# A change to a kernel

A Trainium2 kernel in raw Bass. Each change is traced through the code before it is run; then its result is given, and at the end why.

## The inputs

From the reference program:

~~~python
kernel_name = 'mk_adaln_d1_jaxref_r4_f8030c'
_drawn_inputs = setup_inputs
def setup_inputs(seed: int=0):
    np.random.seed(seed)
    _w = jnp.asarray
    def _L0_attn_setup():
        import jax, jax.numpy as jnp
        import numpy as np
        BATCH, SEQ, D_MODEL, D_STATE = (4, 1024, 512, 256)
        key = jax.random.key(seed)
        kx, kb, kc = jax.random.split(key, 3)
        x = jax.random.normal(kx, (BATCH, SEQ, D_MODEL), dtype=jnp.float32)
        B = jax.random.normal(kb, (D_STATE, D_MODEL), dtype=jnp.float32) * 0.01
        C = jax.random.normal(kc, (D_MODEL, D_STATE), dtype=jnp.float32) * 0.01
        D = jnp.zeros((D_MODEL,), dtype=jnp.float32)
        return {'x': x, 'B': B, 'C': C, 'D': D}
    _L0_attn_in = _L0_attn_setup()
    def _L0_ffn_setup():
        import jax, jax.numpy as jnp
        import numpy as np
        E = 8
        K = 2
        DIM = 512
        INTER = 352
        N_SHARED = 2
        STD = 0.02
        key = jax.random.key(seed)
        ks = jax.random.split(key, 9)
        B, S = (2, 512)
        return {'x': jax.random.normal(ks[0], (B, S, DIM), dtype=jnp.float32), 'gate_w': jax.random.normal(ks[1], (E, DIM), dtype=jnp.float32) * STD, 'router_bias': jnp.zeros((E,), dtype=jnp.float32), 'W1': jax.random.normal(ks[2], (E, DIM, INTER), dtype=jnp.float32) * STD, 'W3': jax.random.normal(ks[3], (E, DIM, INTER), dtype=jnp.float32) * STD, 'W2': jax.random.normal(ks[4], (E, INTER, DIM), dtype=jnp.float32) * STD, 'sw1': jax.random.normal(ks[5], (N_SHARED * INTER, DIM), dtype=jnp.float32) * STD, 'sw3': jax.random.normal(ks[6], (N_SHARED * INTER, DIM), dtype=jnp.float32) * STD, 'sw2': jax.random.normal(ks[7], (DIM, N_SHARED * INTER), dtype=jnp.float32) * STD}
    _L0_ffn_in = _L0_ffn_setup()
    _L0_c = _w((lambda *s: np.random.randn(*s).astype(np.float32) * 0.05)(1, 512))
    _L0_wmod = _w((lambda *s: np.random.randn(*s).astype(np.float32) * 0.05)(512, 6 * 512) * 512 ** (-0.5))
    _d = {'L0_attn_x': _L0_attn_in['x'], 'L0_attn_B': _L0_attn_in['B'], 'L0_attn_C': _L0_attn_in['C'], 'L0_attn_D': _L0_attn_in['D'], 'L0_ffn_gate_w': _L0_ffn_in['gate_w'], 'L0_ffn_router_bias': _L0_ffn_in['router_bias'], 'L0_ffn_W1': _L0_ffn_in['W1'], 'L0_ffn_W3': _L0_ffn_in['W3'], 'L0_ffn_W2': _L0_ffn_in['W2'], 'L0_ffn_sw1': _L0_ffn_in['sw1'], 'L0_ffn_sw3': _L0_ffn_in['sw3'], 'L0_ffn_sw2': _L0_ffn_in['sw2'], 'L0_c': _L0_c, 'L0_wmod': _L0_wmod}
    _x0 = _d['L0_attn_x']
    _d['L0_attn_x'] = jax.random.normal(jax.random.fold_in(jax.random.key(seed), 1), (1, 2048, 512), dtype=_x0.dtype)
    del _x0
    return _d
def setup_inputs(seed=0):
    import zlib
    import numpy as np
    out = dict(_drawn_inputs(seed))
    spreads = {'L0_attn_D': (0.0, 0.325), 'L0_ffn_router_bias': (0.0, 0.8)}
    factors = {'L0_attn_B': 6.532,
     'L0_attn_C': 6.521,
     'L0_ffn_gate_w': 8.0,
     'L0_ffn_W1': 7.96,
     'L0_ffn_W3': 7.806,
     'L0_ffn_W2': 7.794,
     'L0_ffn_sw1': 3.999,
     'L0_ffn_sw3': 3.911,
     'L0_ffn_sw2': 3.904}
    for name, (base, spread) in spreads.items():
        noise = np.random.default_rng([zlib.crc32(name.encode()), seed]).standard_normal(out[name].shape)
        drawn = base * np.exp(spread * noise) if base else spread * noise
        out[name] = jnp.asarray(drawn.astype(out[name].dtype))
    for name, factor in factors.items():
        out[name] = (out[name] * factor).astype(out[name].dtype)
    return out
~~~

## The kernel

This version passes the check below. Parts that the changes do not touch are left out, as marked.

~~~python
from contextlib import ExitStack
import concourse.bass as bass
from concourse import mybir
F32 = mybir.dt.float32
F32R = mybir.dt.float32r
BF16 = mybir.dt.bfloat16
I32 = mybir.dt.int32
U32 = mybir.dt.uint32
ALU = mybir.AluOpType
ACT = mybir.ActivationFunctionType
AX = mybir.AxisListType
P = 128
T, D, N, F, E = 2048, 512, 256, 352, 8
KD, KN = D // P, N // P
NT = T // P
NP = NT // 2
KF = -(-F // P)
FP = KF * P
UP = 2 * F
WSZ = KD * UP + KF * D
WDN = KD * UP
PIECES = [(0, WDN // 2), (WDN // 2, WDN), (WDN, WSZ)]
NW = len(PIECES)
SMAX = 2 * T // P + E
SMIN = 2 * T // P
# ... lines 26 to 31 stand in the diff
_sizes = [("ident", P), ("tri", P), ("ones", P), ("io", 2 * E), ("io8", 2 * E), ("eoff", E),
          ("steps", SMAX), ("thr", NT), ("even", SMAX // 2), ("jseq", E + 2), ("jseq0", E + 2),
# ... lines 34 to 41 left out
TB_ORDER = TB_NEED + SMAX + 1
# ... lines 43 to 46 left out
TB_PAR = TB_ITERS + 2
TBW = TB_PAR + E + 4
def build(nc, x, ccol, wmod, bt, ct, dvec, gwt, rb, w_all, consts, out):
    hs = nc.dram_tensor("hs_rows", (T, D), F32, kind="Internal").ap()
    xs = nc.dram_tensor("xs_rows", (E * R + P, D), F32, kind="Internal").ap()
    ys = nc.dram_tensor("ys_rows", (SMAX * P, D), F32, kind="Internal").ap()
    with ExitStack() as ctx:
        def sb(name, shape, dt=F32):
            return ctx.enter_context(nc.sbuf_tensor(name, shape, dt))
        def sem(name):
            return ctx.enter_context(nc.semaphore(name))
        bank = [ctx.enter_context(nc.psum_tensor(f"bank{i}", [P, 512], F32)) for i in range(8)]
        cst = sb("cst", [P, CW])
        def const(name):
            return cst[:, COL[name][0]:COL[name][1]]
        ident = const("ident")
# ... lines 63 to 70 stand in the diff
        bhi = sb("bhi", [P, KD, N], F32R)
        blo = sb("blo", [P, KD, N], F32R)
        chi = sb("chi", [P, KN, D], F32R)
        clo = sb("clo", [P, KN, D], F32R)
        gw = sb("gw", [P, KD, E])
        rbias = sb("rbias", [P, E])
        cols = sb("cols", [P, 2, KD])
        bsa = sb("bsa", [P, KN])
        c_in = sb("c_in", [P, KD])
        sil = sb("sil", [P, KD])
# ... lines 81 to 91 left out
        xtf = sb("xtf", [P, 2, D])
# ... lines 93 to 96 left out
        ve1 = sb("ve1", [P, 2])
        ve2 = sb("ve2", [P, 2])
# ... lines 99 to 104 stand in the diff
        rc = sb("rc", [P, 2, E])
        rm = sb("rm", [P, 2])
# ... lines 107 to 109 left out
        idx4 = [sb(f"idx4{b}", [P, 4], U32) for b in range(2)]
        sw = sb("sw", [P, 2, NT])
        den = sb("den", [P, NT])
        wts = sb("wts", [P, NT, 2])
        pos = sb("pos", [P, NT, 2])
# ... lines 115 to 127 left out
        xah, xal = sb("xah", [P, 2, D], F32R), sb("xal", [P, 2, D], F32R)
        xbh = thi[:, :, :].rearrange("p a b -> p (a b)").rearrange("p (b d) -> p b d", b=2)
        xbl = tlo[:, :, :].rearrange("p a b -> p (a b)").rearrange("p (b d) -> p b d", b=2)
        s1 = sb("s1", [P, F])
# ... lines 132 to 137 stand in the diff
        fbuf = mods[:, 2, :]
        btr = xtf[:, :, :].rearrange("p b d -> p (b d)").rearrange("p (k n) -> p k n", k=KD)
# ... lines 140 to 142 left out
        ring = [x_all[:, NT // 2 + r * KD:NT // 2 + (r + 1) * KD, :] for r in range(2)] + [
            raw[:, r * KD * D:(r + 1) * KD * D].rearrange("p (k n) -> p k n", k=KD) for r in range(2)]
        l_small = sem("l_small")
        l_gate = sem("l_gate")
# ... lines 147 to 149 left out
        l_w0 = [sem(f"l_w0{k}") for k in range(NW)]
        s_w0 = sem("s_w0")
# ... lines 152 to 158 left out
        s_ga, s_gb = sem("s_ga"), sem("s_gb")
# ... lines 160 to 171 left out
        s_tlo = sem("s_tlo")
# ... lines 173 to 176 left out
        s_xa, s_xb, s_xd = sem("s_xa"), sem("s_xb"), sem("s_xd")
        s_at = sem("s_at")
        s_x1 = sem("s_x1")
        s_u = sem("s_u")
        s_h2 = sem("s_h2")
        s_nat = sem("s_nat")
# ... lines 183 to 188 stand in the diff
        s_fa = sem("s_fa")
        s_scat = sem("s_scat")
# ... lines 191 to 193 left out
        w_hi, w_raw, w_ready = [sem(f"w_hi{k}") for k in range(NW)], sem("w_raw"), sem("w_ready")
        q = {}
        for sec in "ASC":
            for n in ("xt", "xhi", "xlo", "up", "silu", "g", "gt", "ghi", "glo", "dn", "y", "idx"):
                q[sec, n] = sem(f"{n}_{sec}")
            q[sec, "xin"] = [sem(f"xin{j}_{sec}") for j in range(2)]
            q[sec, "ydma"] = [sem(f"ydma{j}_{sec}") for j in range(2)]
# ... lines 201 to 204 left out
        def iterations(eng, body, first=0):
            for it in range(first, 5):
                body(it, it, it)
            with eng.Fori(5, NP) as it:
                body(it, 5, NP - 1)
            for it in range(NP, NP + 4):
                body(it, it, it)
        at = [0]
        def value(eng, v):
            if isinstance(v, int):
                return v
            at[0] += 1
# ... lines 217 to 228 stand in the diff
                n = eng.value_load(ti[0:1, TB_N + e:TB_N + e + 1], min_val=0, max_val=T)
                eng.dma_start(xs[bass.ds(n + e * R, P), :], zrow[:, :]).then_inc(done, 16)
# ... lines 231 to 246 left out
        def _(sp):
# ... lines 248 to 262 left out
            sp.dma_start(dbc, dvec.to_broadcast([P, D])).then_inc(l_attn, 16)
# ... lines 264 to 267 left out
            for k, (a, b) in enumerate(PIECES):
                sp.dma_start(raw[:, a:b], w_all[SHARED_A * P:(SHARED_A + 1) * P, a:b]).then_inc(l_w0[k], 16)
            tiles(1)
            sp.dma_start(gw[:, :, :], gwt).then_inc(l_gate, 16)
            sp.dma_start(rbias[:, :], rb.to_broadcast([P, E])).then_inc(l_gate, 16)
            sp.wait_ge(pchain, 3)
            sp.dma_start(ys[SMIN * P:, :].rearrange("(s p) d -> p s d", p=P),
                         zrow[:, :].unsqueeze(1).to_broadcast([P, SMAX - SMIN, D])).then_inc(s_pad, 16)
            sp.dma_start(xs[E * R:, :], zrow[:, :]).then_inc(s_pad, 16)
            sp.wait_ge(s_mod, 6)
# ... lines 278 to 293 stand in the diff
                    sp.dma_start(hs[bass.ds(p * 2 * P, 2 * P), :].rearrange("(b p) d -> p b d", p=P),
                                 h2[:, :, :]).then_inc(s_nat, 16)
# ... lines 296 to 298 left out
            def load(src, j, row):
                sp.dma_start(xin[:, j, :], src[bass.ds(row, P), :]).then_inc(q["S", "xin"][j], 16)
# ... lines 301 to 303 left out
            sp.wait_ge(s_scat, 64 * NP)
# ... lines 305 to 312 left out
            def next_b(i, j):
                row = row_of(i * 2 + (j + 3))
# ... lines 315 to 353 left out
            for j in range(2):
                sp.wait_ge(q["C", "ydma"][j], 16 * NP)
        @block.gpsimd
        def _(pool):
# ... lines 358 to 361 left out
            def fetch(row, off, slot_free):
# ... lines 363 to 369 stand in the diff
                for k in pieces:
                    a, b = PIECES[k]
                    pool.wait_ge(pchain, 3)
# ... lines 373 to 380 stand in the diff
                    pool.wait_ge(s_t, p * 2 + 2)
                    if lo > 1:
                        pool.wait_ge(s_xd, p)
# ... lines 384 to 390 left out
                    pool.tensor_tensor(xp, xp, tmpa[:, :, :], ALU.add).then_inc(s_xd, 1)
            def body(it, lo, hi):
# ... lines 393 to 410 left out
                    with_d(it, lo, hi)
# ... lines 412 to 441 stand in the diff
            pool.wait_ge(s_ga, 1)
# ... lines 443 to 461 left out
            with pool.Fori(3, jend) as n:
                row = table(n + (TB_ORDER - 1), 0, E)
                fin = table(n + (TB_FIN - 2), 1, SMAX)
                off = table(n + (TB_PAR), 0, WSZ)
# ... lines 466 to 473 left out
            def gather(i, j, first):
                known, used = value(pool, i * 4 + (2 * j + 2)), None if first else value(pool, i * 2 + (j - 1))
# ... lines 476 to 485 left out
            with pool.Fori(1, NP) as i:
# ... lines 487 to 489 left out
        def _(act):
            def hidden(p, j, lo):
                n = p * 2 + (j + 1)
# ... lines 493 to 499 stand in the diff
                act.activation(gth[:, :], bank[4 + j][:, 0:FP], ACT.Copy).then_inc(q["A", "ghi"], 1)
# ... lines 501 to 507 stand in the diff
                    act.wait_ge(s_tT, p + 1)
                    if lo > 1:
                        act.wait_ge(s_stp, p)
                    for j in range(2):
                        act.activation(thi[:, :, j * P:j * P + P],
                                       bank[2 + j][:, :].rearrange("p (k m) -> p k m", k=KD),
                                       ACT.Copy).then_inc(s_thi, 1)
# ... lines 515 to 517 left out
                if live(3, lo, hi):
                    p = it - 3
# ... lines 520 to 535 stand in the diff
                    act.wait_ge(s_stp, p + 1)
# ... lines 537 to 547 left out
                    act.activation(shi[:, :, :], st[:, :, :], ACT.Copy).then_inc(s_shi, 1)
                if is_last(lo):
# ... lines 550 to 555 stand in the diff
                m = WM[i]
# ... lines 557 to 561 left out
                modulation(i)
# ... lines 563 to 568 stand in the diff
            def high(i, j):
                act.wait_ge(q["S", "xt"], i * 2 + (j + 1))
                act.activation(xbh[:, j, :], bank[j][:, :], ACT.Copy).then_inc(q["S", "xhi"], 1)
            def result(i, j, first):
# ... lines 573 to 575 left out
                act.activation(ybuf[:, j, :], bank[5 + j][:, :], ACT.Copy).then_inc(q["S", "y"], 1)
            def step(i, j, c, end):
                first = isinstance(i, int) and end
                if first or not end:
                    if not first:
                        act.wait_ge(q["S", "up"], i * 2 + j)
# ... lines 582 to 598 left out
        def _(pe):
            def product(dst, pairs):
                n = len(pairs)
                for m, (ah, al, bh, bl) in enumerate(pairs):
                    pe.matmul(dst, ah, bh, start=(m == 0), stop=False)
                    pe.matmul(dst, ah, bl, start=False, stop=False)
                    mm = pe.matmul(dst, al, bh, start=False, stop=(m == n - 1))
                return mm
            def modulation(i):
# ... lines 608 to 610 left out
                for k in range(KD):
                    mm = pe.matmul(bank[i % 2][:, :], silb[k], ring[i % 4][:, k, :],
# ... lines 613 to 618 left out
            for j in range(2):
                for k in range(KD):
                    mm = pe.transpose(bank[4 + j][:, k * P:(k + 1) * P], mods[:, j, k * P:(k + 1) * P], ident)
# ... lines 622 to 625 left out
            for n in range(KN):
                for k in range(KD):
                    mm = pe.matmul(bank[6][:, n:n + 1], btr[:, k, n * P:(n + 1) * P],
                                   cols[:, 0, k:k + 1], start=(k == 0), stop=(k == KD - 1))
            mm.then_inc(s_bsaT, 1)
            def transposes(dst, src):
                for k in range(KD):
                    mm = pe.transpose(dst[:, k * P:(k + 1) * P], src[:, k * P:(k + 1) * P], ident)
                return mm
            def up(sec, i, j, off, there=None):
                xh, xl = (xah, xal) if sec == "A" else (xbh, xbl)
                pe.wait_ge(q[sec, "xlo"], i * 2 + (j + 1))
                for m in range(KD):
                    a = slice(m * P, (m + 1) * P)
# ... lines 640 to 648 stand in the diff
                mm.then_inc(q[sec, "up"], 1)
            def down(sec, i, j, off, to, there=None):
                pe.wait_ge(q[sec, "glo"], i * 2 + (j + 1))
                if there:
# ... lines 653 to 659 stand in the diff
                    pe.matmul(dst, gth[:, a], wl, start=False, stop=False)
                    mm = pe.matmul(dst, gtl[:, a], wh, start=False, stop=(m == KF - 1))
                mm.then_inc(q[sec, "dn"], 1)
            def turn_g(dst):
                for m in range(KF):
                    mm = pe.transpose(dst[:, m * P:(m + 1) * P], gbuf[:, m * P:(m + 1) * P], ident)
                return mm
            def body(it, lo, hi):
                if live(1, lo, hi):
                    p = it - 1
                    pe.wait_ge(s_t, p * 2 + 2)
                    if lo > 1:
# ... lines 672 to 677 stand in the diff
                if live(3, lo, hi):
                    p = it - 3
                    pe.wait_ge(s_h2, p * 2 + 2)
                    if lo > 3:
                        pe.wait_ge(q["A", "glo"], p * 2)
                    for j in range(2):
                        mm = transposes(bank[4 + j], h2[:, j, :])
                    mm.then_inc(s_h2T, 1)
                if live(2, lo, hi):
                    p = it - 2
                    pe.wait_ge(s_slo, p + 1)
                    if lo > 2:
                        pe.wait_ge(s_x1, p * 2)
                    if lo == 3:
                        pe.wait_ge(s_modc, 6)
                    if lo > 3:
                        pe.wait_ge(q["A", "y"], (it - 4) * 2 + 1)
                    for j in range(2):
                        t = slice(j * P, (j + 1) * P)
                        mm = product(bank[j][:, :], [(shi[:, n, t], slo[:, n, t], chi[:, n, :], clo[:, n, :])
                                                     for n in range(KN)])
                    mm.then_inc(s_at, 1)
                def last_tile():
# ... lines 701 to 733 stand in the diff
                    pe.matmul(bank[7][:, all_:all_ + E], ones_b[:, :], mask[:, 0, :], start=True, stop=False)
# ... lines 735 to 743 stand in the diff
                    p = it - 1
                    pe.wait_ge(s_thi, p * 2 + 2)
                    pe.wait_ge(s_tlo, p * 2 + 2)
                    if lo > 1:
                        pe.wait_ge(s_tanh, p * 2)
                    for n in range(KN):
                        t = slice(n * P, (n + 1) * P)
                        mm = product(bank[6][:, n * 2 * P:(n + 1) * 2 * P],
# ... lines 752 to 760 stand in the diff
                        pe.wait_ge(q["A", "y"], (it - 4) * 2 + 1)
# ... lines 762 to 767 stand in the diff
            pe.wait_ge(s_foldc, 1)
            pe.wait_ge(s_modc, 5)
            pe.wait_ge(l_gate, 32)
            body(2, 2, 2)
            pe.wait_ge(s_x1, 2)
# ... lines 773 to 786 left out
            def step(i, j, c, end):
                first, last = isinstance(i, int) and end, not isinstance(i, int) and end
                off = pe.snap(off_b[j], min_val=0, max_val=WSZ)
# ... lines 790 to 796 left out
                if not first:
                    off = pe.snap(off_b[1 - j], min_val=0, max_val=WSZ)
# ... lines 799 to 823 left out
        def _(dve):
# ... lines 825 to 843 left out
            def product_a(p, j, lo):
                n = p * 2 + (j + 1)
                dve.wait_ge(q["A", "silu"], n)
                if lo > 3 or j:
                    dve.wait_ge(q["A", "gt"], p * 2 + j)
                dve.tensor_tensor(gbuf[:, 0:F], s1[:, :], bank[3][:, 0:F], ALU.mult).then_inc(q["A", "g"], 1)
            def low_a(p, j, lo):
                dve.wait_ge(q["A", "ghi"], p * 2 + (j + 1))
                dve.tensor_tensor(gtl[:, :], bank[4 + j][:, 0:FP], gth[:, :].bitcast(F32),
                                  ALU.subtract).then_inc(q["A", "glo"], 1)
            def finish_a(p, j, lo):
                dve.wait_ge(q["A", "dn"], p * 2 + (j + 1))
# ... lines 856 to 865 stand in the diff
                for n in which:
                    if n == 0:
                        dve.wait_ge(s_sc, p + 1)
                        ins = dve.tensor_tensor(sel[:, :, :], sc[:, pair, :],
                                                rbias[:, :].unsqueeze(1).to_broadcast([P, 2, E]), ALU.add)
                    else:
                        dve.wait_ge(s_rt, p * KR + n)
                    if n in (1, 7):
                        ins = dve.tensor_reduce(rm[:, :], sel[:, :, :], AX.X, ALU.max)
                    if n in (2, 8):
                        ins = dve.tensor_tensor(ra[:, :, :], sel[:, :, :], of_both(rm), ALU.is_equal)
                    if n in (3, 9):
                        ins = dve.scalar_tensor_tensor(rc[:, :, :], ra[:, :, :], -float(E), io8, ALU.mult, ALU.add)
                    if n in (4, 10):
                        ins = dve.tensor_reduce(ri[:, :], rc[:, :, :], AX.X, ALU.min)
                    if n in (5, 11):
                        ins = dve.tensor_tensor(oh[n // 11][:, pair, :], io, of_both(ri), ALU.is_equal)
                    if n == 6:
                        ins = dve.scalar_tensor_tensor(sel[:, :, :], oh[0][:, pair, :], -BIG, sel[:, :, :],
                                                       ALU.mult, ALU.add)
                    if n == 12:
                        ins = dve.tensor_tensor(mask[:, :, :], oh[0][:, pair, :], oh[1][:, pair, :], ALU.add)
                    if n == 13:
                        dve.wait_ge(s_rank, p + 1)
                        ins = dve.tensor_tensor(rc[:, :, :], bank[7][:, 2 * E:4 * E].rearrange("p (t e) -> p t e", e=E),
                                                rbase[:, :].unsqueeze(1).to_broadcast([P, 2, E]), ALU.add)
                    if n == 14:
                        ins = dve.tensor_tensor(rbase[:, :], bank[7][:, 4 * E:5 * E], rbase[:, :], ALU.add)
                    if n in (15, 17):
                        ins = dve.tensor_tensor(ra[:, :, :], rc[:, :, :], oh[(n - 15) // 2][:, pair, :], ALU.mult)
# ... lines 896 to 904 stand in the diff
            S, J = SMAX, E + 2
# ... lines 906 to 941 left out
            def table_rest():
# ... lines 943 to 952 left out
                link(dve.tensor_scalar(ti[:, TB_OFF:TB_OFF + S + 1], tqi[:, :], float(WSZ), None, ALU.mult), False)
# ... lines 954 to 958 left out
                dve.tensor_copy(ti[:, TB_ORDER:TB_ORDER + J], tr[:, 1:1 + J])
# ... lines 960 to 973 stand in the diff
                    if lo > 1:
                        dve.wait_ge(s_stp, p)
                    for j in range(2):
                        t = slice(j * P, (j + 1) * P)
                        dve.tensor_tensor(tlo[:, :, t], bank[2 + j][:, :].rearrange("p (k m) -> p k m", k=KD),
                                          thi[:, :, t].bitcast(F32), ALU.subtract).then_inc(s_tlo, 1)
# ... lines 980 to 986 stand in the diff
                    p = it - 2
                    dve.wait_ge(s_at, p + 1)
                    dve.wait_ge(s_xd, p + 1)
                    for j in range(2):
                        xt = x_all[:, bass.ds(p * 2 + j, 1), :].rearrange("p a d -> p (a d)")
                        dve.tensor_tensor(xt, bank[j][:, :], xt, ALU.add).then_inc(s_x1, 1)
# ... lines 993 to 998 left out
                if live(2, lo, hi):
# ... lines 1000 to 1002 left out
                    dve.wait_ge(s_x1, done)
# ... lines 1004 to 1006 left out
                if live(0, lo, hi):
                    done = value(dve, it * 2 + 2)
# ... lines 1009 to 1012 left out
                if live(2, lo, hi):
                    done = value(dve, (it - 2) * 2 + 2)
                    dve.wait_ge(l_small, 32)
                    dve.wait_ge(s_bn2, done)
# ... lines 1017 to 1023 stand in the diff
                between(1)
                if live(2, lo, hi):
                    p = it - 2
                    dve.wait_ge(s_st2, p * 2 + 2)
                    if lo > 2:
                        dve.wait_ge(s_h2T, p)
                        dve.wait_ge(s_nat, p * 16)
                    for j in range(2):
                        xt = x_all[:, bass.ds(p * 2 + j, 1), :].rearrange("p a d -> p (a d)")
                        dve.scalar_tensor_tensor(h2[:, j, :], xt, mv2[:, j, 0:1], mods[:, 4, :],
                                                 ALU.subtract, ALU.mult).then_inc(s_u, 1)
# ... lines 1035 to 1053 left out
                if live(0, lo, hi):
# ... lines 1055 to 1058 left out
                    for j in range(2):
                        xt = x_all[:, bass.ds(it * 2 + j, 1), :].rearrange("p a d -> p (a d)")
                        dve.tensor_scalar(tbuf[:, j, :], xt, mv1[:, j, 0:1], rs1[:, j:j + 1],
                                          ALU.subtract, ALU.mult).then_inc(s_t, 1)
                        between(9 + 2 * j, 10 + 2 * j)
                else:
                    between(9, 10, 11, 12)
# ... lines 1066 to 1068 left out
                if live(1, lo, hi):
                    p = it - 1
                    dve.wait_ge(s_shi, p + 1)
# ... lines 1072 to 1089 stand in the diff
            link(dve.tensor_copy(rbase[:, :], const("eoff")))
            link(dve.tensor_copy(ti[:, TB_PAR:TB_PAR + E + 4], const("par")[0:1, :]))
            dve.wait_ge(s_colT, 1)
            for j in range(2):
                cv = bank[4 + j][:, :].rearrange("p (k m) -> p k m", k=KD)[:, :, 0]
# ... lines 1095 to 1097 left out
            for k in range(KD):
# ... lines 1099 to 1110 left out
            dve.tensor_tensor(clo[:, :, :], cga[:, :, :], chi[:, :, :].bitcast(F32), ALU.subtract).then_inc(s_foldc, 1)
            body(1, 1, 1)
# ... lines 1113 to 1118 stand in the diff
            guard(5, xtf, s_gb)
            dve.wait_ge(s_gb, 1)
            link(dve.memset(gbuf[:, F:FP], 0.0))
# ... lines 1122 to 1125 left out
            with dve.Fori(5, NP) as it:
                body(it, 5, NP - 1)
# ... lines 1128 to 1174 left out
            def step(i, j, c, end):
                first, last = isinstance(i, int) and end, not isinstance(i, int) and end
# ... lines 1177 to 1184 left out
                dve.tensor_tensor(gbuf[:, 0:F], s1[:, :], bank[3][:, 0:F], ALU.mult).then_inc(q["S", "g"], 1)
# ... lines 1186 to 1204 left out
def kernel(L0_attn_x, L0_attn_B, L0_attn_C, L0_attn_D, L0_ffn_gate_w, L0_ffn_router_bias, L0_ffn_W1,
# ... lines 1206 to 1219 left out
    s1, s3, s2 = (np.asarray(a) for a in (L0_ffn_sw1, L0_ffn_sw3, L0_ffn_sw2))
# ... lines 1221 to 1259 left out
~~~

## The check

Each version is built for the chip and then run in the instruction-level simulator with its race detector on. The run must end, and the outputs must be finite and agree with the reference within bounds. A version can fail by a data race, a semaphore race, a deadlock, NaN or inf, wrong values, a read of memory that it has not written, or a refusal by the build. The simulator fills memory that was never written with NaN and refuses most reads of bytes that still belong to an earlier tile. The race detector takes semaphore waits and drains, with what follows from them, as order. Queue order serves between TensorE's matmuls and transposes, except in the row-tile case below; on another engine it does not order a compute instruction's write after an earlier compute instruction's read, whatever the distance. It also counts as data races, when nothing orders them, two engines on one PSUM bank and 32-partition quadrant, reads included; two matmuls from different row tiles of one tiling mode into one bank and quadrant; and two Pool instructions in which different Q7 cores both read or both write the same 16 partitions, the cores being counted from each operand's start partition. A wait on an engine's compute instruction covers its earlier compute instructions. Most reads of SBUF or PSUM bytes last written under another tensor's name are refused, padding included.

## Change 1, to the kernel above

~~~diff
--- before.py
+++ after.py
@@ -26,6 +26,8 @@
 R = T + P
 PAD_ACT = 3
 KR = 20
+UPA = UP + E
+SH = KD * E
 SHARED_A, SHARED_B = E + 1, E
 EPS = 1e-5
 BIG = 3.0e38
@@ -63,8 +65,8 @@
         tri_b = sb("tri_b", [P, P], BF16)
         ones_b = sb("ones_b", [P, P], BF16)
         x_all = sb("x_all", [P, NT, D])
-        whi = sb("whi", [P, 2 * WSZ], F32R)
-        wlo = sb("wlo", [P, 2 * WSZ], F32R)
+        whi = sb("whi", [P, SH + 2 * WSZ], F32R)
+        wlo = sb("wlo", [P, SH + 2 * WSZ], F32R)
         raw = sb("raw", [P, WSZ])
         mods = sb("mods", [P, 6, D])
         a12 = sb("a12", [P, 2, D])
@@ -99,6 +101,7 @@
         rs1 = sb("rs1", [P, 2])
         rs2 = sb("rs2", [P, 2])
         sc = sb("sc", [P, NT, E])
+        lg = sb("lg", [P, NT, E])
         oh = [sb("oh1", [P, NT, E]), sb("oh2", [P, NT, E])]
         sel = sb("sel", [P, 2, E])
         ra = sb("ra", [P, 2, E])
@@ -132,6 +135,7 @@
         gbuf = sb("gbuf", [P, FP])
         gth, gtl = sb("gth", [P, FP], F32R), sb("gtl", [P, FP], F32R)
         big3 = sb("big3", [P, SMAX * E + 8])
+        whi_a, wlo_a = (w[:, 0:KD * UPA].rearrange("p (k c) -> p k c", c=UPA) for w in (whi, wlo))
         xin = h2
         ybuf = tmpa
         hrow = [mods[:, 0:2, :], tmpa[:, :, :]]
@@ -183,6 +187,8 @@
         s_h2T = sem("s_h2T")
         s_xtf = sem("s_xtf")
         s_gate = sem("s_gate")
+        s_lg = sem("s_lg")
+        s_gwh, s_gwl = sem("s_gwh"), sem("s_gwl")
         s_sc = sem("s_sc")
         s_rt = sem("s_rt")
         s_hrow = [sem("s_hrow"), sem("s_hrow_last")]
@@ -217,12 +223,20 @@
             reg = eng.alloc_register(f"value{at[0]}")
             eng.reg_mov(reg, v)
             return reg
+        def of_slot_a(w, w_a, k):
+            a, b = PIECES[k]
+            if k < NW - 1:
+                h = KD // (NW - 1)
+                return w_a[:, h * k:h * k + h, E:UPA], raw[:, a:b].rearrange("p (k c) -> p k c", c=UP)
+            return w[:, SH + a:SH + b], raw[:, a:b]
         def pairs_of_b(eng):
             return eng.value_load(ti[0:1, TB_ITERS:TB_ITERS + 1], min_val=NP - 2, max_val=SMAX // 2 - 2) + 2
         def is_last(lo):
             return int(lo == NP + 2)
         def live(lag, lo, hi):
             return lo - lag >= 0 and hi - lag < NP
+        def routes(lo, hi):
+            return lo - 4 >= 0 and hi - 4 < NP - 1
         def pad(eng, first, end, done):
             eng.wait_ge(s_cnt, 1)
             for e in range(first, end):
@@ -278,16 +292,19 @@
             for g in range(2, 4):
                 tiles(g)
             def body(it, lo, hi):
-                if live(3, lo, hi):
-                    p = it - 3
+                if routes(lo, hi):
+                    p = it - 4
                     left = value(sp, p * 64)
                     sp.wait_ge(s_nat, p * 16 + 16)
-                    if is_last(lo):
-                        sp.wait_ge(s_xd, NP)
-                    elif lo > 3:
+                    if lo > 4:
                         sp.wait_ge(s_scat, left)
-                    sp.dma_start(hrow[is_last(lo)], hs[bass.ds(p * 2 * P, 2 * P), :].rearrange("(b p) d -> p b d", p=P)
-                                 ).then_inc(s_hrow[is_last(lo)], 16)
+                    sp.dma_start(hrow[0], hs[bass.ds(p * 2 * P, 2 * P), :].rearrange("(b p) d -> p b d", p=P)
+                                 ).then_inc(s_hrow[0], 16)
+                if is_last(lo):
+                    sp.wait_ge(s_nat, NP * 16)
+                    sp.wait_ge(s_xd, NP)
+                    sp.dma_start(hrow[1], hs[(NP - 1) * 2 * P:NP * 2 * P, :].rearrange("(b p) d -> p b d", p=P)
+                                 ).then_inc(s_hrow[1], 16)
                 if live(2, lo, hi):
                     p = it - 2
                     sp.wait_ge(s_h2, p * 2 + 2)
@@ -363,7 +380,7 @@
                 pool.dma_start(raw[:, :], w_all[bass.ds(row * P, P), :]).then_inc(w_raw, 16)
                 slot_free()
                 for k, (a, b) in enumerate(PIECES):
-                    pool.dma_start(whi[:, bass.ds(off + a, b - a)], w_all[bass.ds(row * P, P), a:b],
+                    pool.dma_start(whi[:, bass.ds(off + (SH + a), b - a)], w_all[bass.ds(row * P, P), a:b],
                                    max_dma_last_dim=8192).then_inc(w_hi[k], 16)
             def low(n, off, pieces=range(NW)):
                 raw_there, hi_there = value(pool, n * 16), value(pool, n * 16)
@@ -373,8 +390,9 @@
                     if k == 0:
                         pool.wait_ge(w_raw, raw_there)
                     pool.wait_ge(w_hi[k], hi_there)
-                    pool.tensor_tensor(wlo[:, bass.ds(off + a, b - a)], raw[:, a:b],
-                                       whi[:, bass.ds(off + a, b - a)].bitcast(F32), ALU.subtract).then_inc(w_ready, 1)
+                    pool.tensor_tensor(wlo[:, bass.ds(off + (SH + a), b - a)], raw[:, a:b],
+                                       whi[:, bass.ds(off + (SH + a), b - a)].bitcast(F32),
+                                       ALU.subtract).then_inc(w_ready, 1)
             def with_d(it, lo, hi):
                 if live(1, lo, hi):
                     p = it - 1
@@ -412,30 +430,29 @@
                 if lo == hi == 3:
                     pool.wait_ge(w_ready, NW)
                     fetch(0, WSZ, lambda: None)
-                def scatter():
-                    p = it - 3
-                    landed, known = value(pool, p * 16 + 16), value(pool, p * KR + KR)
+                def scatter(p, last):
+                    landed, known = 16 if last else value(pool, p * 16 + 16), value(pool, p * KR + KR)
                     pool.wait_ge(s_fold, 1)
-                    pool.wait_ge(s_hrow[is_last(lo)], 16 if is_last(lo) else landed)
+                    pool.wait_ge(s_hrow[last], landed)
                     pool.wait_ge(s_rt, known)
                     for j in range(2):
                         for k in range(2):
                             pool.indirect_dma_start(
-                                xs[:, :], bass.IndirectOffsetOnAxis(ap=idx4[is_last(lo)][:, 2 * j + k:2 * j + k + 1],
-                                                              axis=0),
-                                hrow[is_last(lo)][:, j, :], None).then_inc(s_scat, 16)
+                                xs[:, :], bass.IndirectOffsetOnAxis(ap=idx4[last][:, 2 * j + k:2 * j + k + 1], axis=0),
+                                hrow[last][:, j, :], None).then_inc(s_scat, 16)
                 def add_shared(p, j):
                     pool.wait_ge(q["A", "y"], p * 2 + (j + 1))
                     xt = x_all[:, bass.ds(p * 2 + j, 1), :].rearrange("p a d -> p (a d)")
                     pool.tensor_tensor(xt, xt, fbuf, ALU.add).then_inc(s_fa, 1)
                 if live(4, lo, hi):
                     add_shared(it - 4, 1)
-                if live(3, lo, hi) and is_last(lo):
-                    scatter()
+                if is_last(lo):
+                    scatter(it - 4, 0)
+                    scatter(it - 3, 1)
                 if live(3, lo, hi):
                     add_shared(it - 3, 0)
-                if live(3, lo, hi) and not is_last(lo):
-                    scatter()
+                if routes(lo, hi) and not is_last(lo):
+                    scatter(it - 4, 0)
                 if lo in (NP, NP + 1):
                     low(1, WSZ, [[0, 1], [2]][lo - NP])
             body(0, 0, 0)
@@ -493,7 +510,10 @@
                 act.wait_ge(q["A", "up"], n)
                 if lo > 3 or j:
                     act.wait_ge(q["A", "g"], p * 2 + j)
-                act.activation(s1[:, :], bank[2][:, 0:F], ACT.Silu).then_inc(q["A", "silu"], 1)
+                act.activation(s1[:, :], bank[2][:, E:E + F], ACT.Silu).then_inc(q["A", "silu"], 1)
+                if not is_last(lo):
+                    act.activation(lg[:, bass.ds(p * 2 + j, 1), :].rearrange("p a e -> p (a e)"), bank[2][:, 0:E],
+                                   ACT.Copy).then_inc(s_lg, 1)
                 act.wait_ge(q["A", "gt"], n)
                 if lo > 3 or j:
                     act.wait_ge(q["A", "dn"], p * 2 + j)
@@ -501,7 +521,7 @@
             def first_weights(k):
                 a, b = PIECES[k]
                 act.wait_ge(l_w0[k], 16)
-                act.activation(whi[:, a:b], raw[:, a:b], ACT.Copy).then_inc(s_w0, 1)
+                act.activation(*of_slot_a(whi, whi_a, k), ACT.Copy).then_inc(s_w0, 1)
             def body(it, lo, hi):
                 if live(1, lo, hi):
                     p = it - 1
@@ -520,16 +540,15 @@
                     act.wait_ge(s_h2T, p + 1)
                     if lo > 3:
                         act.wait_ge(q["A", "up"], p * 2)
-                        act.wait_ge(s_gate, p)
-                    else:
-                        act.wait_ge(s_gb, 1)
                     for j in range(2):
                         act.activation(xah[:, j, :], bank[4 + j][:, :], ACT.Copy).then_inc(q["A", "xhi"], 1)
-                        act.activation(xtf[:, j, :], bank[4 + j][:, :], ACT.Copy).then_inc(s_xtf, 1)
-                    act.wait_ge(s_gate, p + 1)
-                    act.activation(sc[:, bass.ds(p * 2, 2), :],
-                                   bank[7][:, 0:2 * E].rearrange("p (b e) -> p b e", b=2),
-                                   ACT.Sigmoid).then_inc(s_sc, 1)
+                        if is_last(lo):
+                            act.activation(xtf[:, j, :], bank[4 + j][:, :], ACT.Copy).then_inc(s_xtf, 1)
+                    if is_last(lo):
+                        act.wait_ge(s_gate, 1)
+                        act.activation(sc[:, bass.ds(p * 2, 2), :],
+                                       bank[7][:, 0:2 * E].rearrange("p (b e) -> p b e", b=2),
+                                       ACT.Sigmoid).then_inc(s_sc, 1)
                     hidden(p, 0, lo)
                 if live(1, lo, hi):
                     p = it - 1
@@ -550,6 +569,11 @@
                     pad(act, E - PAD_ACT, E, s_pad_act)
                 if live(3, lo, hi):
                     hidden(it - 3, 1, lo)
+                    if not is_last(lo):
+                        p = it - 3
+                        act.wait_ge(s_lg, p * 2 + 2)
+                        act.activation(sc[:, bass.ds(p * 2, 2), :], lg[:, bass.ds(p * 2, 2), :],
+                                       ACT.Sigmoid).then_inc(s_sc, 1)
             act.wait_ge(l_small, 32)
             act.activation(sil[:, :], c_in[:, :], ACT.Silu).then_inc(s_sil, 1)
             def modulation(i):
@@ -563,6 +587,8 @@
             body(1, 1, 1)
             first_weights(2)
             modulation(4)
+            act.wait_ge(l_gate, 32)
+            act.activation(whi_a[:, :, 0:E], gw[:, :, :], ACT.Copy).then_inc(s_gwh, 1)
             body(2, 2, 2)
             modulation(5)
             iterations(act, body, 3)
@@ -640,9 +666,12 @@
                     if there and m % (KD // 2) == 0:
                         pe.wait_ge(w_ready, there[m // (KD // 2)])
                     for h in range(2):
-                        w = off + (m * UP + h * F)
-                        wh, wl = whi[:, bass.ds(w, F)], wlo[:, bass.ds(w, F)]
-                        dst = bank[2 + h][:, 0:F]
+                        if sec == "A":
+                            w, n = m * UPA + h * (E + F), F + (1 - h) * E
+                        else:
+                            w, n = off + (SH + m * UP + h * F), F
+                        wh, wl = whi[:, bass.ds(w, n)], wlo[:, bass.ds(w, n)]
+                        dst = bank[2 + h][:, 0:n]
                         pe.matmul(dst, xh[:, j, a], wh, start=(m == 0), stop=False)
                         pe.matmul(dst, xh[:, j, a], wl, start=False, stop=False)
                         mm = pe.matmul(dst, xl[:, j, a], wh, start=False, stop=(m == KD - 1))
@@ -653,7 +682,7 @@
                     pe.wait_ge(w_ready, there)
                 for m in range(KF):
                     a = slice(m * P, (m + 1) * P)
-                    w = off + (WDN + m * D)
+                    w = off + (SH + WDN + m * D)
                     wh, wl = whi[:, bass.ds(w, D)], wlo[:, bass.ds(w, D)]
                     dst = bank[to + j][:, :]
                     pe.matmul(dst, gth[:, a], wh, start=(m == 0), stop=False)
@@ -672,6 +701,7 @@
                         pe.wait_ge(s_tlo, p * 2)
                     if lo > 3:
                         pe.wait_ge(q["A", "g"], (it - 4) * 2 + 2)
+                        pe.wait_ge(s_lg, (it - 4) * 2 + 2)
                     for j in range(2):
                         mm = transposes(bank[2 + j], tbuf[:, j, :])
                     mm.then_inc(s_tT, 1)
@@ -701,33 +731,8 @@
                     if lo > 4:
                         pe.wait_ge(q["A", "y"], (it - 4) * 2)
                     down("A", it - 4, 1, 0, 0)
-                if is_last(lo):
-                    last_tile()
-                if live(3, lo, hi):
-                    p = it - 3
-                    pe.wait_ge(s_xtf, p * 2 + 2)
-                    if lo > 3:
-                        pe.wait_ge(s_sc, p)
-                        pe.wait_ge(s_rt, (it - 4) * KR + 15)
-                    for j in range(2):
-                        for k in range(KD):
-                            mm = pe.matmul(bank[7][:, j * E:(j + 1) * E], xtf[:, j, k * P:(k + 1) * P],
-                                           gw[:, k, :], start=(k == 0), stop=(k == KD - 1))
-                    mm.then_inc(s_gate, 1)
-                    if lo == hi == 3:
-                        pe.wait_ge(w_ready, NW)
-                if live(3, lo, hi):
-                    if live(1, lo, hi):
-                        pe.wait_ge(s_tlo, (it - 1) * 2 + 2)
-                    if lo > 3:
-                        pe.wait_ge(q["A", "g"], (it - 3) * 2)
-                    up("A", it - 3, 0, 0)
-                if live(2, lo, hi):
-                    pe.wait_ge(s_x1, (it - 2) * 2 + 2)
-                if live(4, lo, hi) and not is_last(lo):
-                    last_tile()
-                def ranks():
-                    pe.wait_ge(s_rt, (it - 3) * KR + 13)
+                def ranks(p):
+                    pe.wait_ge(s_rt, p * KR + 13)
                     at_, all_ = 2 * E, 4 * E
                     pe.matmul(bank[7][:, at_:at_ + 2 * E], tri_b[:, :], mask[:, :, :], start=True, stop=False)
                     pe.matmul(bank[7][:, at_ + E:at_ + 2 * E], ones_b[:, :], mask[:, 0, :], start=False, stop=True)
@@ -735,9 +740,36 @@
                     pe.matmul(bank[7][:, all_:all_ + E], ones_b[:, :], mask[:, 1, :],
                               start=False, stop=True).then_inc(s_rank, 1)
                 if is_last(lo):
-                    ranks()
+                    last_tile()
+                    ranks(it - 4)
+                    pe.wait_ge(s_xtf, 2)
+                    pe.wait_ge(s_rt, (it - 4) * KR + 15)
+                    for j in range(2):
+                        for k in range(KD):
+                            mm = pe.matmul(bank[7][:, j * E:(j + 1) * E], xtf[:, j, k * P:(k + 1) * P],
+                                           gw[:, k, :], start=(k == 0), stop=(k == KD - 1))
+                    mm.then_inc(s_gate, 1)
                 if live(3, lo, hi):
-                    pe.wait_ge(s_xtf, (it - 3) * 2 + 2)
+                    if lo == hi == 3:
+                        pe.wait_ge(w_ready, NW)
+                        pe.wait_ge(s_gwl, 1)
+                    if live(1, lo, hi):
+                        pe.wait_ge(s_tlo, (it - 1) * 2 + 2)
+                    if lo > 3:
+                        pe.wait_ge(q["A", "g"], (it - 3) * 2)
+                        pe.wait_ge(s_lg, (it - 3) * 2)
+                    up("A", it - 3, 0, 0)
+                if live(2, lo, hi):
+                    pe.wait_ge(s_x1, (it - 2) * 2 + 2)
+                if live(4, lo, hi) and not is_last(lo):
+                    last_tile()
+                if is_last(lo):
+                    ranks(it - 3)
+                if live(3, lo, hi):
+                    if is_last(lo):
+                        pe.wait_ge(s_xtf, 2)
+                    else:
+                        pe.wait_ge(q["A", "xhi"], (it - 3) * 2 + 2)
                     pe.wait_ge(q["A", "g"], (it - 3) * 2 + 1)
                     turn_g(bank[4]).then_inc(q["A", "gt"], 1)
                 if live(1, lo, hi):
@@ -752,9 +784,9 @@
                                      [(bhi[:, k, t], blo[:, k, t], thi[:, k, :], tlo[:, k, :]) for k in range(KD)])
                     mm.then_inc(s_stp, 1)
                 if live(3, lo, hi):
+                    if not is_last(lo):
+                        pe.wait_ge(s_lg, (it - 3) * 2 + 1)
                     up("A", it - 3, 1, 0)
-                    if not is_last(lo):
-                        ranks()
                 if live(3, lo, hi):
                     p = it - 3
                     if lo > 3:
@@ -762,6 +794,8 @@
                     down("A", p, 0, 0, 0)
                     pe.wait_ge(q["A", "g"], p * 2 + 2)
                     turn_g(bank[5]).then_inc(q["A", "gt"], 1)
+                if routes(lo, hi) and not is_last(lo):
+                    ranks(it - 4)
             pe.wait_ge(s_fold, 1)
             body(1, 1, 1)
             modulation(4)
@@ -856,10 +890,8 @@
                 if lo > 3 or j:
                     dve.wait_ge(s_fa, p * 2 + j)
                 dve.tensor_tensor(fbuf, bank[j][:, :], mods[:, 5, :], ALU.mult).then_inc(q["A", "y"], 1)
-            def route(it, lo, hi, *which):
-                if not live(3, lo, hi):
-                    return
-                p = it - 3
+            def route(p, lo, *which):
+                last = isinstance(p, int) and p == NP - 1
                 pair = bass.ds(p * 2, 2)
                 def of_both(t):
                     return t[:, :].unsqueeze(2).to_broadcast([P, 2, E])
@@ -896,9 +928,9 @@
                     if n in (16, 18):
                         ins = dve.tensor_reduce(pos[:, pair, (n - 16) // 2], ra[:, :, :], AX.X, ALU.add)
                     if n == 19:
-                        if lo > 3 and not is_last(lo):
+                        if lo > 4 and not last:
                             dve.wait_ge(s_scat, p * 64)
-                        rows_of_pair = idx4[is_last(lo)][:, :].rearrange("p (t k) -> p t k", k=2)
+                        rows_of_pair = idx4[last][:, :].rearrange("p (t k) -> p t k", k=2)
                         ins = dve.tensor_scalar(rows_of_pair, pos[:, pair, :], 0.0, None, ALU.add)
                     ins.then_inc(s_rt, 1)
             r0 = slice(0, 1)
@@ -960,14 +992,13 @@
                 dve.tensor_scalar(ti[:, TB_FIN:TB_FIN + J], tr[:, 1 + J:1 + 2 * J], 1.0, None,
                                   ALU.max).then_inc(s_tab, 1)
             def first_weights(k):
-                a, b = PIECES[k]
                 dve.wait_ge(s_w0, k + 1)
-                dve.tensor_tensor(wlo[:, a:b], raw[:, a:b], whi[:, a:b].bitcast(F32),
-                                  ALU.subtract).then_inc(w_ready, 1)
+                (low_, raw_), (high_, _) = of_slot_a(wlo, wlo_a, k), of_slot_a(whi, whi_a, k)
+                dve.tensor_tensor(low_, raw_, high_.bitcast(F32), ALU.subtract).then_inc(w_ready, 1)
             def body(it, lo, hi):
                 def between(*which):
-                    if not is_last(lo):
-                        route(it, lo, hi, *which)
+                    if routes(lo, hi) and not is_last(lo):
+                        route(it - 4, lo, *which)
                 if live(1, lo, hi):
                     p = it - 1
                     dve.wait_ge(s_thi, p * 2 + 2)
@@ -980,7 +1011,10 @@
                 if live(3, lo, hi):
                     p = it - 3
                     for j in range(2):
-                        dve.wait_ge(s_xtf, p * 2 + (j + 1))
+                        if is_last(lo):
+                            dve.wait_ge(s_xtf, j + 1)
+                        else:
+                            dve.wait_ge(q["A", "xhi"], p * 2 + (j + 1))
                         dve.tensor_tensor(xal[:, j, :], bank[4 + j][:, :], xah[:, j, :].bitcast(F32),
                                           ALU.subtract).then_inc(q["A", "xlo"], 1)
                 if live(2, lo, hi):
@@ -1017,7 +1051,8 @@
                     for j in range(2):
                         dve.bn_aggr(mv2[:, j, :], bn2[:, j, :]).then_inc(s_st2, 1)
                 if is_last(lo):
-                    route(it, lo, hi, *range(13))
+                    route(it - 4, lo, *range(KR))
+                    route(it - 3, lo, *range(13))
                 between(0)
                 if live(3, lo, hi):
                     product_a(it - 3, 0, lo)
@@ -1072,18 +1107,16 @@
                     dve.tensor_tensor(slo[:, :, :], st[:, :, :], shi[:, :, :].bitcast(F32),
                                       ALU.subtract).then_inc(s_slo, 1)
                 if is_last(lo):
-                    route(it, lo, hi, *range(13, KR))
+                    route(it - 3, lo, *range(13, KR))
                     low_a(it - 3, 0, lo)
                     table_rows()
                 if live(3, lo, hi):
                     product_a(it - 3, 1, lo)
-                between(13, 14, 15)
                 if live(3, lo, hi):
                     finish_a(it - 3, 0, lo)
-                between(16)
                 if live(3, lo, hi):
                     low_a(it - 3, 1, lo)
-                between(17, 18, 19)
+                between(*range(13, KR))
                 if is_last(lo):
                     table_rest()
             body(0, 0, 0)
@@ -1113,6 +1146,9 @@
             first_weights(2)
             dve.wait_ge(s_foldc, 1)
             dve.wait_ge(l_gate, 32)
+            dve.wait_ge(s_gwh, 1)
+            dve.tensor_tensor(wlo_a[:, :, 0:E], gw[:, :, :], whi_a[:, :, 0:E].bitcast(F32),
+                              ALU.subtract).then_inc(s_gwl, 1)
             dve.wait_ge(s_modc, 5)
             body(2, 2, 2)
             dve.wait_ge(s_modc, 6)
~~~

### Trace

1. Hunks in order.
 - Constants: `UPA = UP + E` = 712, `SH = KD * E` = 32.
 - `whi` and `wlo` grow by SH columns. `lg` [P, NT, E] is new, with views `whi_a`, `wlo_a` of `KD*UPA` columns.
 - Semaphores `s_lg`, `s_gwh`, `s_gwl`; helpers `of_slot_a` and `routes`.
 - SP loads `hrow[0]` one iteration later (p = it-4), with the last pair separate.
 - Pool weight offsets gain SH; `scatter(p, last)` lags by 4.
 - ACT: Silu reads `bank[2][:, E:E+F]`, logits go to `lg`, Sigmoid moves to the end of the body, and `xtf` and the bank 7 gate stay only for the last pair. It also writes `whi_a[:, :, 0:E]`.
 - PE: `up("A")` has a 360-column first half, `s_lg` waits are added, the gate is last-only, and ranks lag by 4.
 - DVE: `route(p, ...)` lags by 4, its waits become `xhi`, and the low part of `gw` is added.

2. Layout. `KD*UPA` = 4*712 = 2848 = WDN (2816) + 32, so the up block ends at SH+WDN, where `down` starts with `off + (SH + WDN + m * D)`. Piece 0 fills k = 0..1 and piece 1 fills k = 2..3 at columns 8..711. Each piece is 2*704 = 1408 columns, which matches `PIECES`. Slot B starts at SH+WSZ and ends at SH+2*WSZ, the tensor's end. In `up`, h=0 takes m*712 for 360 columns and h=1 takes m*712+360 for 352. The output `bank[2][:, 0:360]` holds logits in 0..7 and the W1 part in 8..359, as the new Silu slice expects. 360 fp32 fit one bank. Any unseen alias of `whi` or `wlo` in the omitted lines cannot be judged. SBUF growth is 768 bytes per partition.

3. Are the gate columns written before `up`? ACT does `act.wait_ge(l_gate, 32)`, writes `whi_a`, and increments `s_gwh`. DVE waits `s_gwh`, writes the low part, and increments `s_gwl`. PE at it=3 waits `w_ready` 3 and `s_gwl` 1. DVE already needed `s_modc` 5 from ACT's modulation(4), and the ACT copy sits right behind it and needs nothing later from DVE. No cycle. Both tensors get F32R writes, operands as for the other weights.

4. Bank 2. ACT now reads it twice per tile. `up(p,1)` waits `s_lg` 2p+1, besides `g` 2p+1 at `turn_g`. `up(p,0)` waits `s_lg` 2p, and the transposes at it wait `s_lg` 2(it-4)+2. For p=0 the count reaches 1 before `up(0,1)`. At it=5 the transposes need 4, from pair 1 in it=4. At it=NP+2 the wait is 2(NP-1) = 14, exactly the total made by seven pairs. The last pair produces no `lg`, and its `up(p,1)` skips the wait. Its only bank 2 reader is Silu, covered by `g`. DVE's reads there follow the PE transposes.

5. Banks 4 and 5. DVE's `xal` waits `xhi` 2p+j+1, so ACT has left that bank. In the last pair it waits `s_xtf` j+1, after both ACT reads. `turn_g(bank[4])` waits `xhi` 2p+2 (last: `s_xtf` 2), and `xlo` was already waited by `up(p,0)`. `xal` is rewritten only after `xhi`, which ACT gives after `up` 2p. The removed `s_gb` wait protected `xtf`, which ACT now writes only at it=10. By then `s_h2T` follows DVE work issued long after `guard(5, xtf, s_gb)`.

6. Shared `s_nat`: could a later store's increments meet SP's wait? At it=5, p=1, SP waits 32 while stores 0, 1 and 2 have been issued. Store 2 was issued after `s_h2` 6, and DVE wrote `h2` of pair 2 only after `dve.wait_ge(s_nat, p * 16)` = 32. Thus 32 had been reached by stores 0 and 1 alone. At it=10 both loads work the same way: `s_nat` 112, then 128.

7. `hrow[0]`: load 0 has no scatter before it; load p waits `s_scat` 64p. Pool scatter p waits `s_hrow[0]` 16(p+1) and `s_rt` 20(p+1). DVE step 19 waits `s_scat` 64p before rewriting `idx4[0]`, skipped only at it=4. At it=10, p=6 needs 384 from scatters 0..5, the last issued at Pool's it=9. The final pair uses `hrow[1]` and `idx4[1]`, with `s_hrow[1]` 16. The total is 64*8, as SP expects.

8. Does a DVE write lose its order after an earlier read? `route` n=0 writes `sel`, and formerly `s_sc` carried `s_rt` through the gate. That chain is gone in the loop. However, n=19 of the previous pair executes `dve.wait_ge(s_rt, p * KR + n)`, so increments through n=18 were seen, covering the `sel` reads of n=7, 8. The pending n=19 touches only `pos` and `idx4`. `mask` is rewritten at n=12, after n=13 of the previous pair waited `s_rank`.

9. Bank 7 in the loop: ranks(p) waits 20p+13, beyond the previous pair's reads n=13, 14. PE's ranks sit at the end of the body, and DVE's steps 13..19 also come last, after `low_a(p,1)`. PE needs only steps 0..12, issued earlier, and DVE then gets `s_rank`. No circle.

10. The `is_last` iteration, it=10.
 - PE runs `last_tile()`, then ranks(6), which waits `s_rt` 133. DVE reaches that with `s_sc` 7 from ACT's it=9.
 - DVE steps 13, 14 read bank 7. The gate waits `s_rt` 6*20+15 = 135, which is exactly after n=14.
 - ACT has made both `xtf` parts before waiting `s_gate` 1, and its Sigmoid brings `s_sc` to 8.
 - DVE runs route(7, 0..12). PE's `up(7,0)` needs only `xlo`, `g` and `s_lg`; ranks(7) waits 153, which includes n=0 and hence Sigmoid's read of bank 7.
 - DVE's steps 13..19 come before `low_a`, and `turn_g` follows ranks on PE.
 - Pool's `add_shared(6,1)` needs `finish_a(6,1)`. Its place is in omitted lines, but it depends on `last_tile`, which runs first.
 
 The ranks' `start=True` clears bank bits while no other group is open there.

11. The bounds agree: `routes` is false at it=3 and at it=11, while it=4 gives p=0 and it=9 gives p=5. `is_last` handles 6 and 7 explicitly, so every pair is routed once. `lg` slices for pairs 0..6 are written before Sigmoid through `s_lg` 2p+2.

12. Values: logits come from hi*hi + hi*lo + lo*hi with fp32 accumulation, so only lo*lo and the lo parts' rounding are lost, around fp32 rounding. A top-2 flip needs a gap near that size among 2048 tokens; this is possible but unlikely.

13. Nothing found fails. The riskiest new access is ACT's second read of bank 2 against PE's next `up`, closed by `pe.wait_ge(s_lg, (it - 3) * 2 + 1)`. Remaining doubt rests on omitted uses of `s_gate`, `s_xtf` or the weight buffers. The forecast is a pass.

Verdict before the run: it passes the check (chance of passing: 82 in 100).

### Result

The version passed the check. It also gave the right result on a Trainium2 chip.

## Why change 1 passed

A near version failed with a data race:

~~~text
PsumBankConflict: PSUM bank conflict (core 0): PE WRITE(bank2) and the earlier Activation READ(bank2) both use PSUM bank 2, partitions 0-31, and nothing orders them: the earlier instruction is Activation instruction #33 and engine PE is only synchronized with Activation instructions through #32.
Prior Instruction I-1208 : ACT Activation out=[dt.float32@lg_set+8:[[128, 128], [1, 8]]] in=[dt.float32@bank2_set:[[512, 128], [1, 8]], 0, 1, 0] func=ActivationFunctionType.Copy  update:S[s_lg]++1
[cut]
~~~

From that version to this one:

~~~diff
--- before.py
+++ after.py
@@ -702,4 +702,5 @@
                     if lo > 3:
                         pe.wait_ge(q["A", "g"], (it - 4) * 2 + 2)
+                        pe.wait_ge(s_lg, (it - 4) * 2 + 2)
                     for j in range(2):
                         mm = transposes(bank[2 + j], tbuf[:, j, :])
~~~

ACT now reads bank 2 twice per tile: Silu on columns 8 to 359, then a Copy of columns 0 to 7 into `lg`, with its own `s_lg` increment. PE's older waits on `q["A", "g"]` cover only Silu, because DVE's product waits on `silu`, which fires before the Copy. Each later PE write to bank 2 must therefore be ordered after the Copy as well, which the `s_lg` waits see to here.

The easiest place to miss is the transpose of `tbuf` into `bank[2 + j]`, kept right by `pe.wait_ge(s_lg, (it - 4) * 2 + 2)`. The near version differs only in lacking that line. Its message names a PE write to bank 2 against an ACT Copy from bank 2 to `lg_set+8`, eight columns wide. Offset 8 is tile 1, that is pair 0, j=1. ACT is covered only through #32, and the Copy is #33. #32 is likely that tile's Silu, and the PE write likely the transpose at it=4, where the missing wait asks for 2. The message cuts off the PE instruction.

The deciding rule comes from the check and the message: two engines on one PSUM bank and quadrant need an order, and a wait on an engine's compute instruction covers that instruction and its earlier compute instructions, not a later one. The Trainium skill's PSUM page states the bank and quadrant hazard for the chip too. The two `up` calls have their own waits, `(it - 3) * 2` and `(it - 3) * 2 + 1`.

The trace in hindsight. The forecast was right. Step 4 decided it: it lists all three of PE's `s_lg` waits, including the one that the near version lacks. Its counts recount correctly: 4 at it=5, 14 at it=10. Step 13 singled out the wait before `up(p,1)`, while the near run broke at the transpose wait.

Step 9 is false in "after `low_a(p,1)`": `ranks(p)` and the routing use p = it-4, but the code calls `low_a(it - 3, 1, lo)`, pair p+1. The order argued there still holds.

Step 2's alias question, step 3's placing of `modulation`'s increments and step 10's place of `finish_a(6,1)` rested on left-out lines. The pass leaves no failure from them in this check, nor from step 12's possible top-2 flips on the tested inputs.

To carry over. When a change adds a second reader of a PSUM bank behind an existing one on the same engine, list every later write or read of that bank by another engine, transposes in the next loop trip included, and check that each is ordered after the new reader too, for instance by a wait on its own increment or on that of a later compute instruction of its engine.
